# A change to a kernel

A Trainium2 kernel in raw Bass. Each change is traced through the code before it is run; then its result is given, and at the end why.

## The inputs

The reference program's inputs, by name, type and shape:

~~~text
x: float32 [64, 32, 256]
ctx_1024: float32 [64, 257, 256]
L0_xattn_Wq: float32 [256, 256]
L0_xattn_bq: float32 [256]
L0_xattn_Wk: float32 [256, 256]
L0_xattn_bk: float32 [256]
L0_xattn_Wv: float32 [256, 256]
L0_xattn_bv: float32 [256]
L0_xattn_Wo: float32 [256, 256]
L0_xattn_bo: float32 [256]
L0_attn_Wqkv: float32 [256, 768]
L0_attn_bqkv: float32 [768]
L0_attn_Wout: float32 [256, 256]
L0_attn_bout: float32 [256]
L0_attn_Wgate: float32 [256, 256]
L0_attn_bgate: float32 [256]
L0_attn_pos_bias: float32 [40, 16]
L0_ffn_w_gate: float32 [768, 256]
L0_ffn_w_up: float32 [768, 256]
L0_ffn_w_down: float32 [256, 768]
L1_xattn_Wq: float32 [256, 256]
L1_xattn_bq: float32 [256]
L1_xattn_Wk: float32 [256, 256]
L1_xattn_bk: float32 [256]
L1_xattn_Wv: float32 [256, 256]
L1_xattn_bv: float32 [256]
L1_xattn_Wo: float32 [256, 256]
L1_xattn_bo: float32 [256]
L1_attn_Wqkv: float32 [256, 768]
L1_attn_bqkv: float32 [768]
L1_attn_W1p: float32 [256, 64]
L1_attn_W2p: float32 [256, 64]
L1_attn_plucker_scale: float32 [16]
L1_attn_Wout: float32 [256, 256]
L1_attn_bout: float32 [256]
L1_ffn_w1_w: float32 [1024, 256]
L1_ffn_w1_s: float32 [1024]
L1_ffn_w2_w: float32 [1024, 256]
L1_ffn_w2_s: float32 [1024]
L1_ffn_h1_w: float32 [1024, 1024]
L1_ffn_h1_s: float32 [1024]
L1_ffn_h2_w: float32 [1024, 1024]
L1_ffn_h2_s: float32 [1024]
L1_ffn_w3_w: float32 [256, 1024]
L1_ffn_w3_s: float32 [256]
~~~

## The kernel

This version passes the check below. Parts that the changes do not touch are left out, as marked.

~~~python
import concourse.bass as bass
from concourse import mybir
from contextlib import ExitStack
F32, I16, U16 = mybir.dt.float32, mybir.dt.int16, mybir.dt.uint16
ALU = mybir.AluOpType
ACT = mybir.ActivationFunctionType
AX = mybir.AxisListType
P = 128
D = 256
KI = D // P
NSEQ = 64
L = 32
S = 257
T = NSEQ * L // P
# ... lines 15 to 22 left out
NF0 = F0 // P
F1 = 1024
NF1 = F1 // P
BLK = 512
NB = NSEQ * L // BLK
TPB = BLK // P
EPS = 1e-5
MAGIC = 12582912.0
# ... lines 31 to 33 left out
def perceiver(nc, A, out):
    ctx = ExitStack()
    with ctx:
        def sb(name, shape, dt=F32):
            return ctx.enter_context(nc.sbuf_tensor(name, shape, dt))
        def sem(name):
            return ctx.enter_context(nc.semaphore(name))
        def lanes(name):
            return [sem(f"{name}{l}") for l in range(NL)]
# ... lines 43 to 70 left out
        W0 = 2 * F0 // P * NSEQ * L
        RSIZE = W0 + 2 * 4608 + T * D + 1536
        R = sb("R", [P, RSIZE])
        def view(at, *shape):
            size = 1
            for s in shape:
                size *= s
            assert at + size <= RSIZE
            v = R[:, at:at + size]
            if len(shape) == 2:
                v = v.rearrange("p (a b) -> p a b", b=shape[1])
            elif len(shape) == 3:
                v = v.rearrange("p (a b c) -> p a b c", b=shape[1], c=shape[2])
            elif len(shape) == 4:
                v = v.rearrange("p (a b c d) -> p a b c d", b=shape[1], c=shape[2], d=shape[3])
            return v
        def put(at, sizes):
            places = []
            for s in sizes:
                places.append(at)
                at += s
# ... lines 92 to 117 left out
        rinv = [sb(f"rinv{l}", [P, H]) for l in range(NL)]
        line_at = [put(RSIZE - 320 * (l + 1), [128, 96, 96]) for l in range(NL)]
        pp = [view(a[0], 2, H, 4) for a in line_at]
        la = [view(a[1], H, NLINE) for a in line_at]
        lb = [view(a[2], H, NLINE) for a in line_at]
        lsq = [sb(f"lsq{l}", [P, H]) for l in range(NL)]
        lrn = [sb(f"lrn{l}", [P, H]) for l in range(NL)]
        a = put(W0, [512] * 4 + [1536, 512, 512])
        x0_wq, x0_wk, x0_wv, x0_wo = (view(a[i], KI, D) for i in range(4))
        a0_wqkv, a0_wg, a0_wout = view(a[4], KI, 3 * D), view(a[5], KI, D), view(a[6], KI, D)
        XN = a[6] + 512
        WT = XN + T * D
        wuT, wgT, wdT = view(WT, KI, F0), view(WT + 1536, KI, F0), view(WT + 3072, NF0, D)
        w_nat = [view(XN, 48, 32), view(XN + 1536, 48, 32), view(WT + 4608, 48, 32)]
# ... lines 132 to 146 stand in the diff
        W_PART = [P, 48 // NT, 32]
        f_stats4 = f_stats.rearrange("p (i l) c -> p i l c", l=NL)
        amax = sb("amax", [P, 2 * NF0, NB, 1])
        pmax = sb("pmax", [P, 5])
        allmax = sb("allmax", [P, 5])
# ... lines 152 to 157 stand in the diff
        c_xn, c_xnT, c_q2 = view(a[0], D), view(a[1], KI, P), view(a[2], KI, SPT, 2 * L)
        c_ctx = [view(a[3 + i], KI, S) for i in range(4)]
        c_kT = [view(a[7 + i], KI, S) for i in range(2)]
        c_v = [view(a[9 + i], 2, D) for i in range(4)]
        c_p = [view(a[13 + i], G, S) for i in range(2)]
        c_pT = view(a[15], G, 2, P)
        c_half, c_oT = view(a[16], KI, L), view(a[17], KI, P)
        c_last, c_vlast = view(a[18], KI, NSEQ), view(a[19], KI, NSEQ)
        vlast_seq = c_vlast.rearrange("p a (n c) -> p a n c", c=1)
        c_nmx = [sb(f"c_nmx{i}", [P, G]) for i in range(2)]
        c_sum = [sb(f"c_sum{i}", [P, G]) for i in range(2)]
        c_inv = [sb(f"c_inv{i}", [P, G]) for i in range(2)]
        c_stats, c_mv, c_ve, c_rstd = sb("c_stats", [P, 6]), sb("c_mv", [P, 2]), sb("c_ve", [P, 1]), sb("c_rstd", [P, 1])
        a = put(R1, [KI * F1, KI * F1, NF1 * F1])
# ... lines 172 to 175 left out
        f_xn, f_xnT = view(a[0], TPB, D), view(a[1], KI, BLK)
# ... lines 177 to 180 left out
        g_stats = sb("g_stats", [P, TPB, 6])
        g_mv = sb("g_mv", [P, TPB, 2])
        g_ve = sb("g_ve", [P, TPB])
        g_rstd = sb("g_rstd", [P, TPB])
        magic = sb("magic", [P, 1])
        ps = ctx.enter_context(nc.psum_tensor("ps", [P, 8, 512], F32))
        in_const, in_later_const = sem("in_const"), sem("in_later_const")
        in_x = sem("in_x")
        in_w = {k: sem(f"in_w_{k}") for k in ("x0", "a0", "nat", "x1", "a1", "ffn", "ffn2")}
        posmask_ready, gate_bias_ready, pl_scale_ready, consts_made = map(
            sem, ("posmask_ready", "gate_bias_ready", "pl_scale_ready", "consts_made"))
# ... lines 192 to 198 left out
        s = {n: sem(n) for n in names}
        def tile(n, l):
            return NL * n + l + 1
        dve_link = sem("dve_link")
        passed = {e: sem(f"{e}_passed") for e in ("act", "dve", "pool", "pe")}
        def after(eng, m, value):
            if not (isinstance(value, int) and value <= 0):
                eng.wait_ge(m, value)
        def stand(eng, e):
            eng.sem_inc(passed[e], 1)
        links = {}
        def link(eng, chain, ins):
            links[chain] = links.get(chain, 0) + 1
            ins.then_inc(chain, 1)
            eng.wait_ge(chain, links[chain])
        w_max, w_scale, w_inverse, w_divided, w_rounded = map(
            sem, ("w_max", "w_scale", "w_inverse", "w_divided", "w_rounded"))
# ... lines 216 to 225 stand in the diff
        (k_ready, k_copied, ctx_shifted, v_ready, v_copied, c_s, c_max, c_exp, c_rinv, c_nrm, c_pt, c_ptc,
         c_o, c_halved, c_otc, c_y, c_x) = map(sem, (
             "c_k_ready", "c_k_copied", "c_ctx_shifted", "c_v_ready", "c_v_copied", "c_s", "c_max", "c_exp", "c_rinv",
             "c_nrm", "c_pt", "c_ptc", "c_o", "c_halved", "c_otc", "c_y", "c_x"))
        n_q, n_q2 = map(sem, ("n_q", "n_q2"))
        (g_st, g_mvd, g_ved, g_rs, g_xn, g_xT, g_xTc, g_ab, g_sil, g_h, g_h1, g_ge1, g_h2, g_ge2, g_w3, g_ys,
         g_x, g_out) = map(sem, ("g_st", "g_mvd", "g_ved", "g_rs", "g_xn", "g_xT", "g_xTc", "g_ab", "g_sil",
                                 "g_h", "g_h1", "g_ge1", "g_h2", "g_ge2", "g_w3", "g_ys", "g_x", "g_out"))
        free = {"act": (g_ge2,), "dve": (f0_x, g_ys), "pe": (g_xT,)}
        F0_WEIGHTS = (1, 0, 2)
        def f0_part(k):
            gate, k = k < NF0 * NB, k % (NF0 * NB)
            return gate, k // NF0, k % NF0
        RING1, RING2, RING3 = (4, 5, 0, 1), (2, 3, 4, 5), (0, 1)
# ... lines 240 to 242 left out
        def run_lanes(eng, slots, stages):
            lag = slots // NL
            def a_round(i, steps, i_behind, steps_behind):
                for slot in range(slots):
                    for l in sorted(range(NL), key=lambda l: -((slot - lag * l) % slots)):
                        of_round, n = (steps_behind, i_behind) if slot < lag * l else (steps, i)
                        for at, step in of_round:
                            if at == (slot - lag * l) % slots:
# ... lines 251 to 266 left out
        BIAS_V = {X0: colb[:, BV0, :], A0: colb[:, BVA, :], A1: a1_bv[:, :]}
# ... lines 268 to 273 left out
        def _(sp):
            sp.dma_start(x[:, 0:2, :], A["x"][:, 0:2, :]).then_inc(in_x, 16)
            for d, n in ((ident, "ident"), (par, "par"), (mask_hr, "mask_hr"), (mask4, "mask4"),
                         (causal, "causal"), (colb, "colb"), (rowb, "rowb")):
                sp.dma_start(d[:], A[n]).then_inc(in_const, 16)
            for d, n in ((x0_wq, "x0_wq"), (x0_wk, "x0_wk"), (x0_wv, "x0_wv"), (x0_wo, "x0_wo")):
                sp.dma_start(d, A[n]).then_inc(in_w["x0"], 16)
            def load_ctxk(l, i):
                sp.dma_start(ctxk[l], A["ctxk"][:, NL * i + l]).then_inc(ctxk_in[l], 16)
            for l in range(NL):
                load_ctxk(l, 0)
            sp.dma_start(x[:, 2:T, :], A["x"][:, 2:T, :]).then_inc(in_x, 16)
            for d, n in ((posmask, "posbias"), (a1_bv, "a1_bv"), (a1_bqk, "a1_bqk"), (plscale, "plscale"),
                         (plsign, "plsign"), (w3s, "w3s")):
                sp.dma_start(d[:], A[n]).then_inc(in_later_const, 16)
            for d, n in ((a0_wqkv, "a0_wqkv"), (a0_wg, "a0_wg"), (a0_wout, "a0_wout")):
                sp.dma_start(d, A[n]).then_inc(in_w["a0"], 16)
            for d, n in zip(w_nat, ("w_up", "w_gate", "w_down")):
                sp.dma_start(d, A[n]).then_inc(in_w["nat"], 16)
            for d, n in ((x1_wq, "x1_wq"), (x1_wk, "x1_wk"), (x1_wv, "x1_wv"), (x1_wo, "x1_wo")):
                sp.dma_start(d[:], A[n]).then_inc(in_w["x1"], 16)
            for d, n in ((a1_wqkv, "a1_wqkv"), (a1_wpl, "a1_wpl"), (a1_wout, "a1_wout"), (ffn_s, "ffn_s")):
                sp.dma_start(d[:], A[n]).then_inc(in_w["a1"], 16)
            with sp.Fori(1, NT) as i:
# ... lines 298 to 307 stand in the diff
                for u in range(SPT):
                    n = SPT * i + u
                    sp.wait_ge(v_ready, n + 1)
                    sp.dma_start(c_ctx[u], A["ctxT"][n + SPT]).then_inc(ctx_in[u], 16)
                if i < len(later):
                    sp.wait_ge(f0_x, 1 + T)
                    sp.dma_start(later[i][0], later[i][1]).then_inc(in_w["ffn"], 16)
            sp.wait_ge(s["x_updated"], tile(3 * NT - 1, NL - 1))
            for d, n in ((f_h2, "f_h2"), (f_w3, "f_w3")):
                sp.dma_start(d, A[n]).then_inc(in_w["ffn2"], 16)
            for b in range(NB):
                sp.wait_ge(g_x, TPB * (b + 1))
                sp.dma_start(out[:, TPB * b:TPB * (b + 1), :], x[:, TPB * b:TPB * (b + 1), :]).then_inc(g_out, 16)
            sp.wait_ge(g_out, 16 * NB)
        @block.tensor
        def _(pe):
# ... lines 324 to 430 left out
            def attention(kind, w, steps):
                return (lambda: pe.wait_ge(in_w[w], 16 * WEIGHTS[w]),
                        [(at, lambda l, i, step=step: step(kind, l, i + (NORM if step is p_turn else BASE)[kind]))
                         for at, step in steps])
# ... lines 435 to 440 left out
            for m in F0_WEIGHTS:
                pe.wait_ge(wT_quant, 3 * NT)
                w = w_nat[m].rearrange("p a b -> p (a b)")
                a_n, b_n = (NF0, KI) if m < 2 else (KI, NF0)
                for bi in range(b_n):
                    for ai in range(a_n):
                        at = (bi * a_n + ai) * P
                        if k % 4 == 0 and k // 4 >= 8:
                            pe.wait_ge(wT_copied, k // 4 - 7)
                        r = tr(ps[:, (k // 4) % 8, (k % 4) * P:(k % 4 + 1) * P],
                               w[:, (ai * b_n + bi) * P:(ai * b_n + bi + 1) * P], ident[:])
                        k += 1
                        if k % 4 == 0:
# ... lines 454 to 460 stand in the diff
                    r.then_inc(f0_xT, 1)
            for k in range(2 * NF0 * NB):
                gate, b, f = f0_part(k)
                if gate and f == 0:
                    pe.wait_ge(f0_xq, KI * (b + 1))
                if k < 8:
                    pe.wait_ge(f0_xr, k + 1)
                else:
                    pe.wait_ge(f0_ugc, k - 7)
                project(ps[:, k % 8, :], wgT if gate else wuT, xqT[b], f).then_inc(f0_ug, 1)
            def f0_down(b):
                pe.wait_ge(f0_oq, NF0 * (b + 1))
                for t in range(TPB):
                    if b:
                        pe.wait_ge(f0_x, 1 + TPB * (b - 1) + t + 1)
# ... lines 476 to 490 left out
            def c_keys(u):
                for fo in range(KI):
                    for ki in range(KI):
                        r = mm(ps[:, 4, fo * D:(fo + 1) * D], x1_wk[:, ki, fo * P:(fo + 1) * P],
                               c_ctx[u][:, ki, 0:2 * P], start=(ki == 0), stop=(ki == KI - 1))
                r.then_inc(k_ready, 1)
            def c_values(u, c):
                for ki in range(KI):
                    r = mm(ps[:, 5, c * D:(c + 1) * D], c_ctx[u][:, ki, c * P:(c + 1) * P], x1_wv[:, ki, :],
# ... lines 500 to 510 left out
            def c_turn_probs(n, par, k):
                after(pe, c_ptc, 2 * n + k)
                for g in (2 * k, 2 * k + 1):
                    for c in range(2):
                        at = ((g % 2) * 2 + c) * P
                        r = tr(ps[:, 6, at:at + P], c_p[par][:, g, c * P:(c + 1) * P], ident[:])
# ... lines 517 to 530 left out
            def c_step(i, u, first, last):
                n = SPT * i + u
                after(pe, c_exp, G * n)
# ... lines 534 to 537 left out
                after(pe, c_otc, n - 1)
# ... lines 539 to 568 left out
            pe.wait_ge(f0_ugc, 2 * NF0 * NB)
# ... lines 570 to 612 left out
            def g_turn(b):
                pe.wait_ge(g_xn, b + 1)
                for ki in range(KI):
                    for t in range(TPB):
                        r = tr(ps[:, 6 + ki, t * P:(t + 1) * P], f_xn[:, t, ki * P:(ki + 1) * P], ident[:])
                    r.then_inc(g_xT, 1)
            def g_block(b, last):
                pe.wait_ge(g_xTc, 2 * b + 2)
                for o in range(NF1):
                    if o >= 2:
                        pe.wait_ge(g_h, NF1 * b + o - 1)
                    else:
                        pe.wait_ge(g_ge2, 1 + NF1 * b)
                        pe.wait_ge(g_ys, 1 + TPB * b)
                    project(ps[:, o % 2, :], f_w1, f_xnT, o)
                    project(ps[:, 2 + o % 2, :], f_w2, f_xnT, o).then_inc(g_ab, 1)
                for h, (w, src, done, prev, read, ring) in enumerate((
                        (f_h1, f_ha, g_h1, g_h, g_ge1, RING1), (f_h2, f_hb, g_h2, g_ge1, g_ge2, RING2))):
                    for o in range(NF1):
# ... lines 632 to 638 left out
                        r.then_inc(done, 1)
# ... lines 640 to 643 left out
                for t in range(TPB):
                    if t >= 2:
                        pe.wait_ge(g_ys, 1 + TPB * b + t - 1)
                    else:
                        pe.wait_ge(g_ys, 1 + TPB * b)
# ... lines 649 to 655 left out
            with pe.Fori(0, NB - 1) as b:
                g_block(b, False)
            g_block(NB - 1, True)
        @block.scalar
        def _(act):
            for m in free["act"]:
                act.sem_inc(m, 1)
            af = nc.scalar.activation
            def a_xnT(kind, l, n):
                act.wait_ge(s["xnT_ready"], tile(n, l))
                af(xnT[l], halves(bank[l][0])[:, 0:KI, :], ACT.Copy).then_inc(s["xnT_copied"], 1)
            def a_keys(kind, l, n):
                if kind == A1:
                    act.wait_ge(s["qk_slots_ready"], tile(n - BASE[A1], l))
                    af(qT1[l], bank[l][0], ACT.Copy).then_inc(s["qT_copied"], 1)
                    return
                act.wait_ge(s["qk_ready"], tile(n, l))
                for fo in range(KI):
                    af(kT[l][:, fo * P:(fo + 1) * P], bank[l][0][:, (KI + fo) * P:(KI + fo + 1) * P],
                       ACT.Identity, bias=colb[:, BIAS_K[kind], fo:fo + 1]).then_inc(s["kT_copied"], 1)
                for fo in range(KI):
                    r = af(qT[l][:, fo * P:(fo + 1) * P], bank[l][0][:, fo * P:(fo + 1) * P],
                           ACT.Identity, scale=0.25, bias=qb[:, BIAS_Q[kind] // BQA, fo:fo + 1])
                r.then_inc(s["qT_copied"], 1)
            def a_values(kind, l, n):
                act.wait_ge(s["v_ready"], tile(n, l))
                for fo in range(KI):
                    r = af(vT[l][:, fo * P:(fo + 1) * P], bank[l][1][:, fo * P:(fo + 1) * P], ACT.Identity,
                           bias=BIAS_V[kind][:, fo:fo + 1])
                r.then_inc(s["v_copied"], 1)
            def a_oT(kind, l, n):
                act.wait_ge(s["oT_ready"], tile(n, l))
                af(oT[l], halves(bank[l][0])[:, KI:2 * KI, :], ACT.Copy).then_inc(s["oT_copied"], 1)
            def a_lines(kind, l, n):
                act.wait_ge(s["v_ready"], tile(n, l))
                af(pp[l][:, :, :, :], bank[l][1][:, D:D + 8 * H].rearrange("p (a h c) -> p a h c", a=2, c=4),
                   ACT.Copy).then_inc(s["lines_in"], 1)
            def a_gate(kind, l, n):
                act.wait_ge(s["v_ready"], tile(n, l))
                for fo in range(KI):
                    r = af(gT[l][:, fo, :], halves(bank[l][1])[:, KI + fo, :], ACT.Tanh, scale=0.5,
                           bias=hbg[:, fo:fo + 1])
                r.then_inc(s["gate_tanh"], 1)
            def a_exp(kind, l, n):
                act.wait_ge(s["scores_shifted"], tile(n, l))
                af(pr[l], sc[l], ACT.Exp).then_inc(s["probs_ready"], 1)
            def a_pT(kind, l, n):
                act.wait_ge(s["pT_ready"], tile(n, l))
                af(pT[l], bank[l][1].rearrange("p (g t) -> p g t", t=P), ACT.Copy).then_inc(s["pT_copied"], 1)
            act.wait_ge(in_const, 16 * N_CONST)
            act.wait_ge(gate_bias_ready, 4)
            act.wait_ge(consts_made, 1)
            def attention(kind, steps):
                return (lambda: None,
                        [(at, lambda l, i, step=step: step(kind, l, i + (NORM if step is a_xnT else BASE)[kind]))
                         for at, step in steps])
            run_lanes(act, SLOTS0, [
                attention(X0, [(3, a_xnT), (5, a_keys), (5, a_values), (10, a_exp), (12, a_pT), (16, a_oT)]),
                attention(A0, [(3, a_xnT), (5, a_keys), (5, a_values), (5, a_gate), (10, a_exp), (12, a_pT)])])
            for j, m in enumerate(F0_WEIGHTS):
                for c in range(3):
                    act.wait_ge(wT_turned, 3 * j + c + 1)
                    at = WT + 1536 * m + 512 * c
# ... lines 719 to 724 stand in the diff
                af(xqT[k // KI][:, k % KI, :], ps[:, k, :], ACT.Identity, scale=qinv[:, QX:QX + 1],
                   bias=magic[:, :]).then_inc(f0_xr, 1)
            def f0_evacuate(k):
                gate, b, f = f0_part(k)
# ... lines 729 to 739 stand in the diff
                af(s_int[f % 2], gates[:, f, :], ACT.Copy, scale=65536.0).then_inc(f0_si, 1)
            for k in range(NF0 * NB):
                f0_evacuate(k)
            for f in range(NF0):
                k = NF0 * NB + 4 * f
                for j in range(2):
                    f0_evacuate(k + j)
                if f == 0:
                    act.wait_ge(f0_scale, 2)
                    f0_gate_int(0)
                f0_sigmoid(f)
                if f + 1 < NF0:
                    f0_gate_int(f + 1)
                for j in range(2, 4):
# ... lines 754 to 766 stand in the diff
                for f in range(NF0):
                    af(oq[b % 2][:, f, :], ugb[:, f, b, :], ACT.Identity, scale=qinv[:, QO:QO + 1],
                       bias=magic[:, :]).then_inc(f0_or, 1)
            act.wait_ge(c_vl_ps, 1)
            for fo in range(KI):
                r = af(c_vlast[:, fo, :], ps[:, 6, fo * NSEQ:(fo + 1) * NSEQ], ACT.Identity,
                       bias=colb[:, BV1, fo:fo + 1])
            r.then_inc(c_vl_done, 1)
            def c_keys(par, n):
                act.wait_ge(k_ready, n + 1)
                for fo in range(KI):
                    r = af(c_kT[par][:, fo, 0:2 * P], ps[:, 4, fo * D:(fo + 1) * D], ACT.Identity,
                           bias=colb[:, BK1, fo:fo + 1])
                r.then_inc(k_copied, 1)
            def c_values(u, n):
                act.wait_ge(v_ready, n + 1)
                af(c_v[u].rearrange("p c e -> p (c e)"), ps[:, 5, :], ACT.Copy).then_inc(v_copied, 1)
            def c_exps(par, n):
                after(act, c_pt, 2 * (n - 1))
                for g in range(G):
                    if g % 2 == 0:
                        act.wait_ge(c_max, 2 * n + g // 2 + 1)
                    af(c_p[par][:, g, :], ps[:, g, 0:S], ACT.Exp, bias=c_nmx[par][:, g:g + 1],
                       accum_out=c_sum[par][:, g:g + 1]).then_inc(c_exp, 1)
            def c_step(i, u, first, last):
                n = SPT * i + u
                c_exps(u % 2, n)
                more = not (last and u >= 2)
                if more:
                    c_keys(u % 2, n + 2)
                if more:
                    after(act, c_o, n - 1)
# ... lines 799 to 808 stand in the diff
            with act.Fori(1, T - 1) as i:
                for u in range(SPT):
                    c_step(i, u, False, False)
            for u in range(SPT):
                c_step(T - 1, u, False, True)
            act.wait_ge(c_x, T)
            act.wait_ge(consts_made, 2)
            run_lanes(act, SLOTS1, [
                attention(A1, [(3, a_xnT), (4, a_lines), (4, a_values), (14, a_keys), (19, a_exp), (21, a_pT),
                               (25, a_oT)])])
            for l in range(NL):
                act.wait_ge(s["x_updated"], tile(3 * NT - 1, l))
            def g_turned(b):
                for ki in range(KI):
                    act.wait_ge(g_xT, 1 + 2 * b + ki + 1)
                    af(f_xnT[:, ki, :], ps[:, 6 + ki, :], ACT.Copy).then_inc(g_xTc, 1)
            def g_block(b, last):
                for o in range(NF1):
# ... lines 827 to 829 left out
                    af(f_silu[:, o % 2, :], ps[:, o % 2, :], ACT.Silu, scale=ffn_s[:, 0, o:o + 1]).then_inc(g_sil, 1)
                for o in range(NF1):
                    act.wait_ge(g_h1, NF1 * b + o + 1)
                    af(f_hb[:, o, :], ps[:, RING1[o % 4], :], ACT.Gelu, scale=ffn_s[:, 2, o:o + 1]).then_inc(g_ge1, 1)
                if not last:
                    g_turned(b + 1)
                for o in range(NF1):
                    act.wait_ge(g_h2, NF1 * b + o + 1)
                    af(f_ha[:, o, :], ps[:, RING2[o % 4], :], ACT.Gelu, scale=ffn_s[:, 3, o:o + 1]).then_inc(g_ge2, 1)
            g_turned(0)
            with act.Fori(0, NB - 1) as b:
                g_block(b, False)
            g_block(NB - 1, True)
        @block.vector
        def _(dve):
# ... lines 845 to 875 left out
            def d_slots(kind, l, i, n):
                m = n - BASE[A1]
                dve.wait_ge(s["qk_ready"], tile(n, l))
                for d, c, done in ((qs[l], 0, "q_evac"), (ks[l], 1, "k_slots")):
                    src = bank[l][0][:, c * D:(c + 1) * D].rearrange("p (h e) -> p h e", e=HD)
                    b = a1_bqk[:, c * D:(c + 1) * D].rearrange("p (h e) -> p h e", e=HD)
                    r = v.tensor_tensor(d[:, :, 0:HD], src, b, ALU.add)
                    if c == 1:
                        r.then_inc(s["q_evac"], 1)
            def d_lines(kind, l, i, n):
                m = n - BASE[A1]
                dve.wait_ge(s["lines_sq"], tile(m, l))
                v.tensor_reduce(lsq[l][:, :], lb[l][:, :, :], AX.X, ALU.add).then_inc(s["lines_sum"], 1)
                dve.wait_ge(s["lines_sum"], 2 * (NL * m + l) + 1)
                v.tensor_scalar(lsq[l][:, :], lsq[l][:, :], 1e-24, None, ALU.max).then_inc(s["lines_sum"], 1)
            def d_mask(kind, l, i, n):
                dve.wait_ge(s["scores_ready"], tile(n, l))
                mk = posmask if kind == A0 else causal
                if kind != A1:
                    grid = dict(c=4, w=2, k=2 * L)
                    raw = ps[:, 2 * l:2 * l + 2, 0:D].rearrange("p w (c k) -> p w c k", k=2 * L)
                    v.tensor_tensor(sc[l].rearrange("p h k -> p (h k)").rearrange("p (c w k) -> p w c k", **grid), raw,
                                    mk[:, :].rearrange("p (c w k) -> p w c k", **grid), ALU.add)\
                        .then_inc(s["scores_masked"], 1)
                    return
                v.scalar_tensor_tensor(sc[l].rearrange("p c k -> p (c k)"), bank[l][0], 0.25, mk[:, :],
                                       ALU.mult, ALU.add).then_inc(s["scores_masked"], 1)
            def d_max(kind, l, i, n):
                dve.wait_ge(s["scores_masked"], tile(n, l))
                v.tensor_reduce(nmx[l][:, :], sc[l], AX.X, ALU.max, negate=True).then_inc(s["max_ready"], 1)
            def d_shift(kind, l, i, n):
                dve.wait_ge(s["max_ready"], tile(n, l))
                v.tensor_tensor(sc[l], sc[l], nmx[l][:, :].unsqueeze(2).broadcast_to([P, H, L]), ALU.add)\
                    .then_inc(s["scores_shifted"], 1)
            def d_sums(kind, l, i, n):
                dve.wait_ge(s["probs_ready"], tile(n, l))
                v.tensor_reduce(rsum[l][:, :], pr[l], AX.X, ALU.add).then_inc(s["sum_ready"], 1)
# ... lines 913 to 922 left out
            def d_gate_out(kind, l, i, n):
                dve.wait_ge(s["oT_ready"], tile(n, l))
                dve.wait_ge(s["gate_tanh"], tile(n - BASE[A0], l))
                v.scalar_tensor_tensor(oT[l], gT[l], 1.0, halves(bank[l][0])[:, KI:2 * KI, :], ALU.add, ALU.mult)\
                    .then_inc(s["oT_gated"], 1)
            def d_add(kind, l, i, n):
                dve.wait_ge(s["y_ready"], tile(n, l))
                dve.wait_ge(s["x_biased"], tile(n - BASE[kind] + NORM[kind], l))
                v.tensor_tensor(xl[:, i, l, :], xl[:, i, l, :], bank[l][1][:, 0:D], ALU.add)\
# ... lines 932 to 935 left out
            def d_w_max(kind, m, i, n):
                if m < 3:
                    w, wm, ws, wi = w_part(m, i)
                    v.tensor_reduce(wm, w, AX.X, ALU.max, apply_absolute_value=True).then_inc(w_max, 1)
# ... lines 940 to 954 left out
            def d_w_round(kind, m, i, n):
                if m < 3:
                    w, wm, ws, wi = w_part(m, i)
                    dve.wait_ge(w_divided, 3 * i + m + 1)
                    v.tensor_scalar(w, w, MAGIC, None, ALU.add).then_inc(w_rounded, 1)
            def d_w_multiply(kind, m, i, n):
                if m < 3:
                    w, wm, ws, wi = w_part(m, i)
                    dve.wait_ge(w_rounded, 3 * i + m + 1)
                    v.scalar_tensor_tensor(w, w, -MAGIC, ws.broadcast_to(W_PART), ALU.add, ALU.mult)\
# ... lines 965 to 968 left out
            def attention(kind, steps, enter=lambda: None):
                return (enter, [(at, lambda l, i, step=step: step(
                    kind, l, i, i + (NORM if step in (d_norm, d_scale) else BASE)[kind])) for at, step in steps])
            v.memset(magic[:, :], MAGIC)
# ... lines 973 to 976 left out
            for n, at in enumerate((BQ0, BQA)):
                v.tensor_scalar(qb[:, n, :], colb[:, at, :], 0.25, None, ALU.mult).then_inc(gate_bias_ready, 1)
            dve.wait_ge(in_x, 32)
            def enter_a0():
                dve.wait_ge(in_later_const, 16 * N_LATER_CONST)
                v.tensor_tensor(posmask[:, :], posmask[:, :], causal[:, :], ALU.add).then_inc(posmask_ready, 1)
# ... lines 983 to 997 left out
            def scales(i0, i1, done):
                dve.wait_ge(f0_allmax, done)
                link(dve, dve_link, v.tensor_scalar(qsc[:, i0:i1], allmax[:, i0:i1], 1.0 / QMAX, 1e-12,
                                                    ALU.mult, ALU.max))
                v.reciprocal(qinv[:, i0:i1], qsc[:, i0:i1]).then_inc(f0_scale, 1)
                dve.wait_ge(f0_scale, done)
            def quantized(o, i, k):
                return v.tensor_scalar(o, i, -MAGIC, qsc[:, k:k + 1], ALU.add, ALU.mult)
            def absmax(o, i):
                v.tensor_reduce(o, i, AX.X, ALU.max, apply_absolute_value=True).then_inc(f0_ugm, 1)
            gates, ups = ug[:, NF0:, :], ug[:, 0:NF0, :]
            ugb = ug.rearrange("p f (b t) -> p f b t", t=BLK)
            dve.wait_ge(f0_stats, T)
# ... lines 1011 to 1021 stand in the diff
                xk = xqT[k // KI][:, k % KI, :]
                quantized(xk, xk, QX).then_inc(f0_xq, 1)
            for k in range(NF0 * NB):
                gate, b, f = f0_part(k)
                dve.wait_ge(f0_ugc, k + 1)
                absmax(amax[:, NF0 + f, b, :], ugb[:, NF0 + f, b, :])
            dve.wait_ge(f0_ugm, NF0 * NB)
            v.tensor_reduce(pmax[:, QG:QG + 1], amax[:, NF0:, :, 0], AX.XY, ALU.max).then_inc(f0_pmax, 1)
# ... lines 1030 to 1036 stand in the diff
                    gate, b, fu = f0_part(k)
                    dve.wait_ge(f0_ugc, k + 1)
                    absmax(amax[:, fu, b, :], ugb[:, fu, b, :])
                if f == NF0 - 1:
                    dve.wait_ge(f0_ugm, 2 * NF0 * NB + f)
                    v.tensor_reduce(pmax[:, QU:QU + 1], amax[:, 0:NF0, :, 0], AX.XY, ALU.max).then_inc(f0_pmax, 1)
                if f % 2:
                    dve.wait_ge(f0_sg, f + 1)
                    v.tensor_scalar(s_int[f % 2], gates[:, f, :], 65536.0, None, ALU.mult).then_inc(f0_si, 1)
                f0_product(f)
                if f == NF0 - 1:
                    scales(QU, QU + 1, 3)
                dve.wait_ge(f0_g2, f + 1)
                absmax(amax[:, NF0 + f, 0, :], gates[:, f, :])
            dve.wait_ge(f0_ugm, 2 * NF0 * NB + NF0)
            v.tensor_reduce(pmax[:, QS:QS + 1], amax[:, NF0:, 0, 0], AX.X, ALU.max).then_inc(f0_pmax, 1)
            dve.wait_ge(f0_allmax, 4)
            link(dve, dve_link, v.tensor_tensor(allmax[:, QS:QS + 1], allmax[:, QS:QS + 1], qsc[:, QG:QG + 1], ALU.mult))
            link(dve, dve_link, v.tensor_scalar(qsc[:, QS:QS + 1], allmax[:, QS:QS + 1], 1.0 / (65536.0 * QMAX), 1e-12,
                                                ALU.mult, ALU.max))
            link(dve, dve_link, v.reciprocal(qinv[:, QS:QS + 1], qsc[:, QS:QS + 1]))
            v.scalar_tensor_tensor(qinv[:, QS:QS + 1], qinv[:, QS:QS + 1], 1.0 / 65536.0, qsc[:, QG:QG + 1],
                                   ALU.mult, ALU.mult).then_inc(f0_scale, 1)
# ... lines 1060 to 1071 stand in the diff
            v.tensor_reduce(pmax[:, QO:QO + 1], amax[:, 0:NF0, 0, 0], AX.X, ALU.max).then_inc(f0_pmax, 1)
            dve.wait_ge(f0_allmax, 5)
            link(dve, dve_link, v.tensor_tensor(allmax[:, QO:QO + 1], allmax[:, QO:QO + 1], qus[:, :], ALU.mult))
            link(dve, dve_link, v.tensor_scalar(qsc[:, QO:QO + 1], allmax[:, QO:QO + 1], 1.0 / QMAX, 1e-12,
                                                ALU.mult, ALU.max))
            link(dve, dve_link, v.reciprocal(qinv[:, QO:QO + 1], qsc[:, QO:QO + 1]))
            v.tensor_tensor(qinv[:, QO:QO + 1], qinv[:, QO:QO + 1], qus[:, :], ALU.mult).then_inc(f0_scale, 1)
            def f0_out_quant(b):
                for f in range(NF0):
                    dve.wait_ge(f0_or, NF0 * b + f + 1)
                    quantized(oq[b % 2][:, f, :], oq[b % 2][:, f, :], QO).then_inc(f0_oq, 1)
            def f0_add(b):
                for t in range(TPB):
                    dve.wait_ge(f0_y, TPB * b + t + 1)
                    xt = x[:, TPB * b + t, :]
                    v.tensor_tensor(xt, xt, ps[:, t, 0:D], ALU.add).then_inc(f0_x, 1)
# ... lines 1088 to 1099 left out
            def c_spread_query(t):
                dve.wait_ge(n_q, t + 1)
                for fo in range(KI):
                    for hh in range(2):
                        r = v.tensor_scalar(c_q2[:, fo, :, hh * L:(hh + 1) * L],
                                            ps[:, 7, fo * P:(fo + 1) * P].rearrange("p (u q) -> p u q", q=L),
                                            colb[:, BQ1, fo:fo + 1], par[:, 2 + hh:3 + hh], ALU.add, ALU.mult)
                r.then_inc(n_q2, 1)
            def c_evacuate(n):
                after(dve, c_o, n)
# ... lines 1110 to 1113 left out
            def c_extract(n, u):
                dve.wait_ge(c_o, n + 1)
                o = ps[:, 7, D:D + P].rearrange("p (a t) -> p a t", a=KI)
                v.scalar_tensor_tensor(c_half, o[:, :, 0:L], par[:, 0:1],
                                       vlast_seq[:, :, n, :].broadcast_to([P, KI, L]), ALU.mult, ALU.add)\
                    .then_inc(c_halved, 1)
                dve.wait_ge(c_halved, n + 1)
                v.scalar_tensor_tensor(c_oT[:, :, u * L:(u + 1) * L], o[:, :, L:2 * L], par[:, 1:2], c_half,
                                       ALU.mult, ALU.add).then_inc(c_otc, 1)
            def c_add(i):
                dve.wait_ge(c_y, i + 1)
                dve.wait_ge(s["x_biased"], N1 + i + 1)
                v.tensor_tensor(x[:, i, :], x[:, i, :], ps[:, 7, 0:D], ALU.add).then_inc(c_x, 1)
            def c_step(i, u, first, last):
                n = SPT * i + u
                for half in range(2):
                    dve.wait_ge(c_s, 2 * n + half + 1)
                    v.tensor_reduce(c_nmx[u % 2][:, 2 * half:2 * half + 2], ps[:, 2 * half:2 * half + 2, 0:S], AX.X,
# ... lines 1132 to 1188 left out
            xb = x[:, :, :].rearrange("p (b t) d -> p b t d", t=TPB)
            def g_norm(b):
                for t in range(TPB):
                    v.bn_stats(g_stats[:, t, :], xb[:, b, t, :]).then_inc(g_st, 1)
                dve.wait_ge(g_st, TPB * b + TPB)
                stand(dve, "dve")
                for t in range(TPB):
# ... lines 1196 to 1198 left out
                for t in range(TPB):
# ... lines 1200 to 1202 left out
            def g_block(b, last):
# ... lines 1204 to 1209 left out
                for t in range(TPB):
                    dve.wait_ge(g_w3, TPB * b + t + 1)
                    v.tensor_tensor(f_y[:, t % 2, :], ps[:, RING3[t % 2], 0:D], w3s[:, :], ALU.mult).then_inc(g_ys, 1)
                    dve.wait_ge(g_ys, 1 + TPB * b + t + 1)
                    v.tensor_tensor(xb[:, b, t, :], xb[:, b, t, :], f_y[:, t % 2, :], ALU.add).then_inc(g_x, 1)
            g_norm(0)
            with dve.Fori(0, NB - 1) as b:
                g_block(b, False)
            g_block(NB - 1, True)
        @block.gpsimd
        def _(pool):
            p = nc.gpsimd
            def rsqrt(l, n):
                pool.wait_ge(s["mv_ready"], tile(n, l))
                stand(pool, "pool")
                p.tensor_scalar(vare[l][:, :], mv[l][:, 1:2], EPS, None, ALU.add).then_inc(s["vare_ready"], 1)
# ... lines 1226 to 1228 left out
            def bias(l, i, n, k):
                pool.wait_ge(s["xn_ready"], tile(n, l))
                p.tensor_tensor(xl[:, i, l, :], xl[:, i, l, :], rowb[:, k, :], ALU.add)\
# ... lines 1232 to 1235 left out
            def attention(kind, steps):
                return (lambda: None, [(at, lambda l, i, step=step: step(kind, l, i)) for at, step in steps])
            def b_rsqrt(kind, l, i):
                rsqrt(l, i + NORM[kind])
            def b_bias(kind, l, i):
                bias(l, i, i + NORM[kind], BOUT[kind])
            def b_values(kind, l, i):
                pool.wait_ge(s["v_turned"], tile(i + BASE[kind], l))
                p.tensor_tensor(vbd[l].rearrange("p c (r e) -> p c r e", e=HD),
                                vq[l].rearrange("p (c e) -> p c e", e=HD).unsqueeze(2).broadcast_to([P, H, J, HD]),
                                (half4 if kind == A0 else mask4)[:, :].unsqueeze(1).unsqueeze(3).broadcast_to([P, H, J, HD]),
                                ALU.mult)\
                    .then_inc(s["v_spread"], 1)
# ... lines 1249 to 1273 stand in the diff
                p.tensor_scalar(c_ve[:, :], c_mv[:, 1:2], EPS, None, ALU.add).then_inc(s["vare_ready"], 1)
                pool.wait_ge(s["vare_ready"], N1 + t + 1)
                p.tensor_tensor(c_rstd[:, :], c_ve[:, :], minus_half[:, 0:1], ALU.pow).then_inc(s["rstd_ready"], 1)
            def c_bias(t):
                pool.wait_ge(s["xn_ready"], N1 + t + 1)
                p.tensor_tensor(x[:, t, :], x[:, t, :], rowb[:, BO1, :], ALU.add).then_inc(s["x_biased"], 1)
            def c_shift(u, i):
                pool.wait_ge(ctx_in[u], 16 * (i + 1))
                p.tensor_tensor(c_ctx[u][:, :, 0:S - 1], c_ctx[u][:, :, 0:S - 1],
                                c_ctx[u][:, :, S - 1:S].broadcast_to([P, KI, S - 1]), ALU.subtract).then_inc(ctx_shifted, 1)
            def c_step(i, u, first, last):
                n = SPT * i + u
                if not (last and u >= 1):
                    c_shift((u + 3) % SPT, i + (u + 3) // SPT)
                pool.wait_ge(c_rinv, n + 1)
                p.tensor_tensor(c_p[u % 2][:, :, 0:S - 1], c_p[u % 2][:, :, 0:S - 1],
                                c_inv[u % 2][:, :].unsqueeze(2).broadcast_to([P, G, S - 1]), ALU.mult).then_inc(c_nrm, 1)
                if u == 0 and not last:
                    c_rsqrt(i + 1)
                if u == 2 and not last:
# ... lines 1294 to 1299 stand in the diff
                c_step(0, u, True, False)
            with pool.Fori(1, T - 1) as i:
                for u in range(SPT):
                    c_step(i, u, False, False)
            for u in range(SPT):
                c_step(T - 1, u, False, True)
            pool.wait_ge(c_x, T)
            pool.wait_ge(consts_made, 2)
            pool.wait_ge(pl_scale_ready, 2)
            def lines(l, m):
                p1, p2 = pp[l][:, 0], pp[l][:, 1]
                pool.wait_ge(s["lines_in"], tile(m, l))
                pairs = ((0, 0, 1, 3), (3, 1, 2, 2), (5, 2, 3, 1))
                for dst, u, w in ((la[l], p1, p2), (lb[l], p2, p1)):
                    for at, pi, pj, k in pairs:
                        r = p.tensor_tensor(dst[:, :, at:at + k], u[:, :, pi:pi + 1].broadcast_to([P, H, k]),
# ... lines 1316 to 1338 left out
            def g_rsqrt(b):
                pool.wait_ge(g_mvd, TPB * b + TPB)
                stand(pool, "pool")
                p.tensor_scalar(g_ve[:, :], g_mv[:, :, 1], EPS, None, ALU.add).then_inc(g_ved, 1)
                pool.wait_ge(g_ved, b + 1)
                p.tensor_tensor(g_rstd[:, :], g_ve[:, :], minus_half[:, 0:TPB], ALU.pow).then_inc(g_rs, 1)
            with pool.Fori(0, NB) as b:
                g_rsqrt(b)
def kernel(**inputs):
# ... lines 1348 to 1372 left out
    arrays = {
# ... lines 1374 to 1401 left out
        "ctxT": ctxt.reshape(NSEQ, S, KI, P).transpose(0, 3, 2, 1),
# ... lines 1403 to 1407 left out
    A = {k: nc.dram_tensor(f"in_{k}", v.shape, F32, kind="ExternalInput").ap() for k, v in arrays.items()}
    out = nc.dram_tensor("out", (P, T, D), F32, kind="ExternalOutput").ap()
    perceiver(nc, A, out)
# ... lines 1411 to 1413 left out
~~~

## The check

Each version is built for the chip and then run in the instruction-level simulator with its race detector on. The run must end, and the outputs must be finite and agree with the reference within bounds. A version can fail by a data race, a semaphore race, a deadlock, NaN or inf, wrong values, a read of memory that it has not written, or a refusal by the build. The simulator fills memory that was never written with NaN and refuses most reads of bytes that still belong to an earlier tile.

## Change 1, to the kernel above

~~~diff
--- before.py
+++ after.py
@@ -132,15 +132,16 @@
         ug = view(0, 2 * NF0, NSEQ * L)
         xall = view(0, T, D)
         xqT = [view(W0 + b * 1024, KI, BLK) for b in range(NB)]
-        g_int = [view(XN + i * 1024, 1024).bitcast(I16) for i in range(2)]
+        g_int = [view(at, 1024).bitcast(I16) for at in (XN, XN + 1024, WT + 1536)]
         s_int = [view(XN + (2 + i) * 1024, 1024).bitcast(U16) for i in range(2)]
         g2_int = [view(XN + i * 1024, 1024).bitcast(I16) for i in range(4)]
-        up_int = [view(W0 + i * 1024, 1024).bitcast(I16) for i in range(3)]
+        up_int = [view(W0 + i * 1024, 1024).bitcast(I16) for i in range(4)]
         oq = [view(W0 + i * 3072, NF0, BLK) for i in range(2)]
         f_stats = sb("f_stats", [P, T, 6])
         f_mv = sb("f_mv", [P, T, 2])
         f_ve = sb("f_ve", [P, T])
         f_rstd = sb("f_rstd", [P, T])
+        f_nmr = sb("f_nmr", [P, T])
         wmax = sb("wmax", [P, 3, 48, 1])
         wsc = sb("wsc", [P, 3, 48, 1])
         winv = sb("winv", [P, 3, 48, 1])
@@ -152,6 +153,7 @@
         qsc = sb("qsc", [P, 5])
         qinv = sb("qinv", [P, 5])
         qus = sb("qus", [P, 1])
+        xmax = sb("xmax", [P, 2])
         QX, QG, QU, QS, QO = range(5)
         a = put(NF0 * NSEQ * L, [256, 256, 512] + [KI * S] * 6 + [512] * 4 + [G * S] * 2 + [1024, 64, 256, 128, 128])
         assert a[-1] + 128 <= R1
@@ -216,10 +218,10 @@
         wT_quant, wT_turned, wT_copied = sem("wT_quant"), sem("wT_turned"), sem("wT_copied")
         f0_stats, f0_mv, f0_ve, f0_rstd, f0_pmax, f0_allmax, f0_scale = map(
             sem, ("f0_stats", "f0_mv", "f0_ve", "f0_rstd", "f0_pmax", "f0_allmax", "f0_scale"))
-        f0_xn, f0_xT, f0_xr, f0_xq, f0_ug, f0_ugc, f0_ugm = map(
-            sem, ("f0_xn", "f0_xT", "f0_xr", "f0_xq", "f0_ug", "f0_ugc", "f0_ugm"))
-        f0_gi, f0_sg, f0_si, f0_g2, f0_ui, f0_ur, f0_up, f0_gj, f0_o = map(
-            sem, ("f0_gi", "f0_sg", "f0_si", "f0_g2", "f0_ui", "f0_ur", "f0_up", "f0_gj", "f0_o"))
+        f0_xn, f0_xna, f0_xmax, f0_xT, f0_xr, f0_xq, f0_ug, f0_ugc, f0_ugm = map(
+            sem, ("f0_xn", "f0_xna", "f0_xmax", "f0_xT", "f0_xr", "f0_xq", "f0_ug", "f0_ugc", "f0_ugm"))
+        f0_gi, f0_sg, f0_si, f0_g2, f0_ui, f0_gj, f0_o = map(
+            sem, ("f0_gi", "f0_sg", "f0_si", "f0_g2", "f0_ui", "f0_gj", "f0_o"))
         f0_or, f0_oq, f0_y, f0_x = map(sem, ("f0_or", "f0_oq", "f0_y", "f0_x"))
         c_last_in, c_vl_ps, c_vl_done, c_kl_done = map(sem, ("c_last_in", "c_vl_ps", "c_vl_done", "c_kl_done"))
         ctx_in = [sem(f"ctx_in{i}") for i in range(4)]
@@ -298,10 +300,11 @@
                 for l in range(NL):
                     sp.wait_ge(s["v_ready"], tile(i - 1, l))
                     load_ctxk(l, i)
+            sp.wait_ge(f0_gj, 2)
+            for n in range(4):
+                sp.dma_start(c_ctx[n], A["ctxT"][n]).then_inc(ctx_in[n], 16)
             sp.wait_ge(f0_gj, NF0)
             sp.dma_start(c_last, A["ctx_last"]).then_inc(c_last_in, 16)
-            for n in range(4):
-                sp.dma_start(c_ctx[n], A["ctxT"][n]).then_inc(ctx_in[n], 16)
             later = ((f_w1, A["f_w1"]), (f_w2, A["f_w2"])) + tuple(
                 (f_h1[:, k:k + 2, :], A["f_h1"][:, k:k + 2, :]) for k in range(0, NF1, 2))
             for i in range(T - 1):
@@ -454,7 +457,7 @@
                             r.then_inc(wT_turned, 1)
             pe.wait_ge(wT_copied, 9)
             for b in range(NB):
-                pe.wait_ge(f0_xn, TPB * (b + 1))
+                pe.wait_ge(f0_xn if b < NB // 2 else f0_xna, TPB * (b % (NB // 2) + 1))
                 for ki in range(KI):
                     for t in range(TPB):
                         r = tr(ps[:, KI * b + ki, t * P:(t + 1) * P], xall[:, TPB * b + t, ki * P:(ki + 1) * P], ident[:])
@@ -719,6 +722,10 @@
                     af(view(at, 512), ps[:, (3 * j + c) % 8, :], ACT.Copy).then_inc(wT_copied, 1)
             ugb = ug.rearrange("p f (b t) -> p f b t", t=BLK)
             gates, ups = ug[:, NF0:, :], ug[:, 0:NF0, :]
+            act.wait_ge(f0_rstd, 2)
+            for t in range(T // 2, T):
+                af(xall[:, t, :], x[:, t, :], ACT.Identity, scale=f_rstd[:, t:t + 1], bias=f_nmr[:, t:t + 1])\
+                    .then_inc(f0_xna, 1)
             act.wait_ge(f0_scale, 1)
             for k in range(KI * NB):
                 act.wait_ge(f0_xT, k + 1)
@@ -729,11 +736,11 @@
                 act.wait_ge(f0_ug, k + 1)
                 af(ugb[:, NF0 * gate + f, b, :], ps[:, k % 8, :], ACT.Copy).then_inc(f0_ugc, 1)
             def f0_gate_int(f):
-                after(act, f0_g2, f - 1)
-                af(g_int[f % 2], gates[:, f, :], ACT.Identity, scale=qinv[:, QG:QG + 1]).then_inc(f0_gi, 1)
+                after(act, f0_g2, f - 2)
+                af(g_int[f % 3], gates[:, f, :], ACT.Identity, scale=qinv[:, QG:QG + 1]).then_inc(f0_gi, 1)
             def f0_sigmoid(f):
                 act.wait_ge(f0_gi, f + 1)
-                af(gates[:, f, :], g_int[f % 2], ACT.Sigmoid, scale=qsc[:, QG:QG + 1]).then_inc(f0_sg, 1)
+                af(gates[:, f, :], g_int[f % 3], ACT.Sigmoid, scale=qsc[:, QG:QG + 1]).then_inc(f0_sg, 1)
             def f0_sig_int(f):
                 act.wait_ge(f0_sg, f + 1)
                 after(act, f0_g2, f - 1)
@@ -754,13 +761,18 @@
                     f0_evacuate(k + j)
                 if f % 2 == 0:
                     f0_sig_int(f)
+            def f0_up_int(f):
+                after(act, f0_o, f - 3)
+                af(up_int[f % 4], ups[:, f, :], ACT.Identity, scale=qinv[:, QU:QU + 1]).then_inc(f0_ui, 1)
             act.wait_ge(f0_scale, 3)
             for f in range(3):
-                af(up_int[f], ups[:, f, :], ACT.Identity, scale=qinv[:, QU:QU + 1]).then_inc(f0_ui, 1)
+                f0_up_int(f)
             act.wait_ge(f0_scale, 4)
             for f in range(NF0):
                 after(act, f0_o, f - 3)
                 af(g2_int[f % 4], gates[:, f, :], ACT.Identity, scale=qinv[:, QS:QS + 1]).then_inc(f0_gj, 1)
+                if f + 3 < NF0:
+                    f0_up_int(f + 3)
             def f0_out_round(b):
                 if b >= 2:
                     act.wait_ge(f0_y, TPB * (b - 1))
@@ -799,10 +811,11 @@
                     c_values((u + 2) % 4, n + 2)
             c_keys(0, 0)
             c_values(0, 0)
+            act.wait_ge(f0_scale, 5)
+            f0_out_round(0)
             c_keys(1, 1)
             c_values(1, 1)
-            act.wait_ge(f0_scale, 5)
-            for b in range(NB):
+            for b in range(1, NB):
                 f0_out_round(b)
             for u in range(SPT):
                 c_step(0, u, True, False)
@@ -1011,11 +1024,15 @@
             for t in range(T):
                 v.bn_aggr(f_mv[:, t, :], f_stats[:, t, :]).then_inc(f0_mv, 1)
             dve.wait_ge(f0_rstd, 1)
-            for t in range(T):
+            for t in range(T // 2):
                 v.tensor_scalar(xall[:, t, :], x[:, t, :], f_mv[:, t, 0:1], f_rstd[:, t:t + 1],
                                 ALU.subtract, ALU.mult).then_inc(f0_xn, 1)
-            dve.wait_ge(f0_xn, T)
-            v.tensor_reduce(pmax[:, QX:QX + 1], xall, AX.XY, ALU.max, apply_absolute_value=True).then_inc(f0_pmax, 1)
+            for h, done in enumerate((f0_xn, f0_xna)):
+                dve.wait_ge(done, T // 2)
+                v.tensor_reduce(xmax[:, h:h + 1], xall[:, h * T // 2:(h + 1) * T // 2, :], AX.XY, ALU.max,
+                                apply_absolute_value=True).then_inc(f0_xmax, 1)
+            dve.wait_ge(f0_xmax, 2)
+            v.tensor_tensor(pmax[:, QX:QX + 1], xmax[:, 0:1], xmax[:, 1:2], ALU.max).then_inc(f0_pmax, 1)
             scales(QX, QX + 1, 1)
             for k in range(KI * NB):
                 dve.wait_ge(f0_xr, k + 1)
@@ -1030,7 +1047,7 @@
             scales(QG, QG + 1, 2)
             def f0_product(f):
                 dve.wait_ge(f0_si, f + 1)
-                v.tensor_tensor(gates[:, f, :], s_int[f % 2], g_int[f % 2], ALU.mult).then_inc(f0_g2, 1)
+                v.tensor_tensor(gates[:, f, :], s_int[f % 2], g_int[f % 3], ALU.mult).then_inc(f0_g2, 1)
             for f in range(NF0):
                 for j in range(4):
                     k = NF0 * NB + 4 * f + j
@@ -1060,12 +1077,8 @@
             link(dve, dve_link, v.tensor_tensor(qus[:, :], qsc[:, QS:QS + 1], qsc[:, QU:QU + 1], ALU.mult))
             for f in range(NF0):
                 dve.wait_ge(f0_gj, f + 1)
-                if f < 3:
-                    dve.wait_ge(f0_ui, f + 1)
-                    v.tensor_tensor(ups[:, f, :], g2_int[f % 4], up_int[f], ALU.mult).then_inc(f0_o, 1)
-                else:
-                    dve.wait_ge(f0_up, f - 2)
-                    v.tensor_tensor(ups[:, f, :], g2_int[f % 4], ups[:, f, :], ALU.mult).then_inc(f0_o, 1)
+                dve.wait_ge(f0_ui, f + 1)
+                v.tensor_tensor(ups[:, f, :], g2_int[f % 4], up_int[f % 4], ALU.mult).then_inc(f0_o, 1)
                 dve.wait_ge(f0_o, f + 1)
                 absmax(amax[:, f, 0, :], ups[:, f, :])
             dve.wait_ge(f0_ugm, 2 * NF0 * NB + 2 * NF0)
@@ -1249,25 +1262,17 @@
             run_lanes(pool, SLOTS0, [attention(kind, [(0, b_rsqrt), (2, b_bias), (7, b_values)]) for kind in (X0, A0)])
             pool.wait_ge(f0_mv, T)
             p.tensor_scalar(f_ve[:, :], f_mv[:, :, 1], EPS, None, ALU.add).then_inc(f0_ve, 1)
-            pool.wait_ge(f0_ve, 1)
+            p.tensor_scalar(f_nmr[:, :], f_mv[:, :, 0], -1.0, None, ALU.mult).then_inc(f0_ve, 1)
+            pool.wait_ge(f0_ve, 2)
             p.tensor_tensor(f_rstd[:, :], f_ve[:, :], minus_half[:, 0:T], ALU.pow).then_inc(f0_rstd, 1)
+            pool.wait_ge(f0_rstd, 1)
+            p.tensor_tensor(f_nmr[:, :], f_nmr[:, :], f_rstd[:, :], ALU.mult).then_inc(f0_rstd, 1)
             def all_max(k):
                 pool.wait_ge(f0_pmax, k + 1)
                 p.partition_all_reduce(allmax[:, k:k + 1], pmax[:, k:k + 1], P, bass.bass_isa.ReduceOp.max)\
                     .then_inc(f0_allmax, 1)
-            def f0_up_round(f):
-                up = ug[:, f, :]
-                p.tensor_scalar(up, up, qinv[:, QU:QU + 1], MAGIC, ALU.mult, ALU.add).then_inc(f0_ur, 1)
-                pool.wait_ge(f0_ur, f - 2)
-                p.tensor_scalar(up, up, -MAGIC, 1.0, ALU.add, ALU.mult).then_inc(f0_up, 1)
-            for k in (QX, QG, QU):
+            for k in (QX, QG, QU, QS):
                 all_max(k)
-            pool.wait_ge(f0_scale, 3)
-            f0_up_round(3)
-            all_max(QS)
-            for f in (4, 5):
-                f0_up_round(f)
-            all_max(QO)
             def c_rsqrt(t):
                 pool.wait_ge(s["mv_ready"], N1 + t + 1)
                 stand(pool, "pool")
@@ -1294,6 +1299,7 @@
                     c_bias(i + 1)
             for u in range(3):
                 c_shift(u, 0)
+            all_max(QO)
             c_rsqrt(0)
             c_bias(0)
             for u in range(SPT):
~~~

### Trace

1. The hunks, in order.
 - `g_int` gains a third slot at `WT + 1536`, and `up_int` a fourth at `W0 + 3072`. `f_nmr` and `xmax` are new SBUF tensors (T and 2 floats).
 - Semaphores `f0_xna` and `f0_xmax` are added; `f0_ur` and `f0_up` go.
 - SP loads `c_ctx[0..3]` after `f0_gj` 2 instead of `NF0`.
 - PE waits on `f0_xn` or `f0_xna` by block.
 - ACT writes the second half of `xall`. `f0_gate_int` now waits `f - 2` and uses `f % 3`. `f0_up_int` covers all six rows. `f0_out_round(0)` comes before `c_keys(1, 1)`.
 - DVE norms half of `xall`, reduces two halves, and reads `g_int[f % 3]` and `up_int[f % 4]`.
 - Pool makes `f_nmr`, drops `f0_up_round`, and does `all_max(QO)` after three `c_shift` calls.

2. Numbers. `wuT` is 1536 floats, so F0 = 768 and NF0 = 6. T = 16, NB = 4, W0 = 2\*6\*2048 = 24576. `a[6]` = 28672, XN = 29184, WT = 33280, RSIZE = 39424. `wgT` is 34816 to 36352, and `xqT` is 24576 to 28672. Gate rows start at 12288, 2048 floats each.

3. Does `g_int[2]`, 34816 to 35840, overwrite `wgT` while PE still reads it? Its first write is `f0_gate_int(2)`. Before that ACT ran `for k in range(NF0 * NB): f0_evacuate(k)`, each behind `act.wait_ge(f0_ug, k + 1)`. `f0_part` puts gate projections at k < 24, so every `wgT` read has finished. `g2_int` spans 29184 to 33280 and misses this slot. Closed by the `f0_ug` wait.

4. `up_int[3]` is 27648 to 28672, inside `xqT[3]`. It is first written at `f0_up_int(3)`, behind `act.wait_ge(f0_scale, 3)`, which follows every up evacuation. `oq[1]` starts at 27648 but is written only after `f0_scale` 5, after every `f0_o`. Reuse: `f0_up_int(4)` waits `f0_o` 1, the product that read slot 0. No overlap in time.

5. Early context load. `c_ctx[0..3]` starts at 12288 + 256 + 256 + 512 = 13312 and ends at 13312 + 4\*514 = 15368, so it touches gate rows 0 and 1 only (12288 to 16384). `f0_gj` 2 means ACT has read both. DVE's `absmax` over those rows precedes `f0_scale` 4, for which ACT waited. The load is ordered.

6. Norm split. Pool's two `f0_ve` increments are both awaited (`f0_ve, 2`). `f0_rstd` reaches 2 only after a wait for 1, and ACT waits for 2, so `f_nmr` holds -mean\*rstd. ACT writes rows 8 to 15 and gives `f0_xna` 8. PE for b = 2 waits `f0_xna` 4 and for b = 3 waits 8; b = 0 and 1 wait `f0_xn` 4 and 8. DVE reduces each half after 8, awaits `f0_xmax` 2, and joins them. ACT accepts scale and bias as `[128,1]` pointer operands, as the Trainium skill's ScalarE page states. The lane buffers formerly in this region stand in omitted lines; ACT is behind DVE and Pool through `f0_mv`.

7. The `g_int` wait. `f0_gate_int(f)` overwrites slot f % 3, last used by f - 3; `f0_product(f - 3)` has finished once `f0_g2` is f - 2. For its own buffer the weaker wait is exact. The old wait was `f - 1`. Did the old wait order anything else?

8. `f0_si` is incremented by two engines: ACT in `f0_sig_int(f)` for even f, and DVE for odd f by `v.tensor_scalar(s_int[f % 2], gates[:, f, :], 65536.0, ...).then_inc(f0_si, 1)`. `f0_product(f)` waits `f0_si` f + 1, which assumes increments in f order.
 - ACT at f = 2 runs evacuations 32 and 33, `f0_sigmoid(2)`, `f0_gate_int(3)`, evacuations 34 and 35, then `f0_sig_int(2)`.
 - Before the change, `f0_gate_int(3)` waited `f0_g2` 2. Product 1 had then finished, and DVE's f = 1 increment with it, before ACT's f = 2 increment.
 - After the change, `f0_gate_int(3)` waits `f0_g2` 1, and `f0_sig_int(2)` itself waits only `f0_g2` f - 1 = 1.

9. Does another wait on ACT hold `f0_sig_int(2)` behind DVE's f = 1? The evacuations wait `f0_ug`, for which PE waits on `f0_ugc`, ACT's own count. `f0_sigmoid(2)` waits `f0_gi` 3, ACT's own. `f0_sig_int` waits `f0_sg` 3, ACT's own. The only DVE count is `f0_g2` 1, from product 0. DVE after product 0 still has the 2048-element `absmax` of gate row 0, four 512-element `absmax` calls for f = 1, and then the `tensor_scalar`. Nothing orders the two increments.

10. Run it. After product 0, `f0_si` is 1. ACT may finish `f0_gate_int(3)`, two evacuations and `f0_sig_int(2)`, giving `f0_si` 2. DVE issues the `tensor_scalar` into `s_int[1]` and then `f0_product(1)` waits `f0_si` 2. That wait can be met by ACT's increment while DVE's own write is in flight. The Trainium skill's VectorE page says the drain does not make a same-engine read after write safe, so the wait matters. At one element per cycle, the `absmax` rows take about 2.1 us plus four times about 0.5 us. ACT's two 2048-element passes and two 512-element ones take about the same, so either order is plausible.

11. The pattern repeats at f = 4: `f0_gate_int(5)` now waits `f0_g2` 3 rather than 4, and `f0_sig_int(4)` waits 3, so DVE's f = 3 increment is unordered with ACT's f = 4.

12. Remaining places. `f0_o`, `f0_ui` and `f0_gj` have one incrementing engine each. Pool's `all_max(QO)` follows three `c_shift` calls that need `ctx_in` 16, fed after `f0_gj` 2, which does not depend on QO; no cycle. ACT's `f0_out_round(0)` after `f0_scale` 5 needs QO only. PE's order there is in omitted lines.

13. Weighing. The buffer placements, the early load and the norm split close. The fault is `f0_si`: the loosened `f0_g2` wait removed the only ordering between ACT's even and DVE's odd increments, so the wait for 2 can be met by different increments. A data race on `s_int[1]` would be its consequence. The forecast is a semaphore race.

Verdict before the run: it fails with a semaphore race (chance of passing: 5 in 100).

### Result

The version failed with a semaphore race.

~~~text
SemaphoreRace: Activation (I-4155) increments semaphore 190:f0_si from 2 to 3 and is not ordered after DVE (I-5800)'s wait for it >= 2, which can be met by DVE (I-5798) (incremented it to 2) and also by this update: on hardware the wait may pass after either.
~~~

## Trying a fix

Step 8 found it: I-4155 is ACT's `f0_sig_int(2)` raising `f0_si` from 2 to 3, I-5798 is DVE's `tensor_scalar` for f = 1, and I-5800 is the wait in `f0_product(1)`. ACT must await product f - 1 before `f0_sig_int(f)`; `f0_gate_int` can keep its third slot.

~~~diff
--- before.py
+++ after.py
@@ -744,5 +744,5 @@
             def f0_sig_int(f):
                 act.wait_ge(f0_sg, f + 1)
-                after(act, f0_g2, f - 1)
+                after(act, f0_g2, f)
                 af(s_int[f % 2], gates[:, f, :], ACT.Copy, scale=65536.0).then_inc(f0_si, 1)
             for k in range(NF0 * NB):
~~~

`f0_g2` reaches f only after product f - 1, which follows DVE's wait for `f0_si` f and its odd increment. ACT's increments at f = 2 and 4 are then ordered. No cycle appears: product f - 1 needs only evacuations, sigmoids and integers that ACT issued earlier. The remaining risk is a second fault in the early context load or in the moved `f0_out_round(0)`, whose PE side is left out. Chance of passing: 84 in 100.

The patched version passed the check.

The run confirms that ordering ACT's even increments behind product f - 1 ends the race; the patched version was not run on a chip. The patch cures the fault and gives up `f0_sig_int(f)` beside product f - 1. "ACT must await product f - 1" is too strong: order after DVE's increment to f suffices. "needs only evacuations, sigmoids and integers" is false: product 1 also needs DVE's `tensor_scalar`.

## Why change 1 failed

The rule is the race detector's: an increment that a wait did not count, but that can meet it in place of one it counted, must be ordered after that wait or after the increments it counted. `f0_si` counts two engines in turn. Before the change, the `f - 1` wait in `f0_gate_int`, written for buffer reuse, also kept that turn.

On a chip product 1 could start with its `s_int[1]` write in flight. The Trainium skill's VectorE page denies that the drain makes a same-engine read after write safe, but its measured cases are a `[P,1]` scalar and a tail read; whether this full-row read goes stale is not run.

The trace in hindsight. The forecast of the trace was right. Step 8 decided it, with step 9 showing that no other wait on ACT holds `f0_sig_int(2)` behind DVE's f = 1 increment. The result bears out for f = 2 that nothing orders the two increments, but not the timing in step 10; the f = 4 pair of step 11 is not named by the message, but follows from the same lines, and the patch orders it too. The `s_int[1]` consequence in step 13 was not reported. Step 6 on the lane buffers and step 12 on PE's order leaned on left-out lines; the run of the patched version shows no fault there.

To carry over. When a buffer gains a slot and its reuse wait is loosened, check what else that wait ordered, in particular a semaphore that two engines increment in turn and whose waits count on that turn.
